# A change to a kernel

A Trainium2 kernel in raw Bass. Each change is traced through the code before it is run; then its result is given, and at the end why.

## The inputs

From the reference program:

~~~python
kernel_name = 'mk_gnn_ffn_d1_gnn_r8_a0ba56'
_drawn_inputs = setup_inputs
def setup_inputs(seed: int=0):
    np.random.seed(seed)
    _w = jnp.asarray
    def _rec_inputs():
        import jax
        import jax.numpy as jnp
        _gk = jax.random.key(seed)
        x = -6.415e-05 + 1 * jax.random.normal(jax.random.fold_in(_gk, 1), (1250, 512), jnp.float32)
        _s = jax.random.randint(jax.random.fold_in(_gk, 2), (10000,), 0, 1250, jnp.int32)
        _d = jax.random.randint(jax.random.fold_in(_gk, 3), (10000,), 0, 1250, jnp.int32)
        _loop = jnp.arange(1250, dtype=jnp.int32)
        src = jnp.concatenate([_s, _d, _loop])
        dst = jnp.concatenate([_d, _s, _loop])
        _o = jnp.argsort(dst, stable=True)
        src = src[_o]
        dst = dst[_o]
        edge_attr_512 = -8.16379e-05 + 0.999858 * jax.random.normal(jax.random.fold_in(_gk, 12), (21250, 512), jnp.float32)
        return (x, src, dst, edge_attr_512)
    x, src, dst, edge_attr_512 = _rec_inputs()
    def _L0_gnn_setup():
        import jax, jax.numpy as jnp
        import numpy as np
        N_NODES = 2500
        N_EDGES = 25000
        N_SEG = 16
        EXTENT = 32
        N_PATHS = 64
        OP_SIZE = N_SEG * EXTENT
        key = jax.random.key(seed)
        k1, k2, k3, k4, k5, k6 = jax.random.split(key, 6)
        x_nodes = jax.random.normal(k1, (N_NODES, OP_SIZE), dtype=jnp.float32)
        x_edges = jax.random.normal(k2, (N_EDGES, OP_SIZE), dtype=jnp.float32)
        path_coeffs = jax.random.normal(k3, (N_PATHS,), dtype=jnp.float32)
        src = jax.random.randint(k4, (N_EDGES,), 0, N_NODES, dtype=jnp.int64)
        dst = jax.random.randint(k5, (N_EDGES,), 0, N_NODES, dtype=jnp.int64)
        path_indices = jax.random.randint(k6, (N_PATHS, 3), 0, N_SEG, dtype=jnp.int64)
        return {'x_nodes': x_nodes, 'x_edges': x_edges, 'path_coeffs': path_coeffs, 'src': src, 'dst': dst, 'path_indices': path_indices}
    _L0_gnn_all = _L0_gnn_setup()
    _L0_gnn_in = {k: v for k, v in _L0_gnn_all.items() if k in ('path_coeffs', 'path_indices')}
    del _L0_gnn_all
    def _L0_ffn_setup():
        import jax, jax.numpy as jnp
        import numpy as np
        FP8_MAX = 448.0
        K, N = (512, 512)
        key = jax.random.key(seed)
        kx, kw = jax.random.split(key)
        x = jax.random.normal(kx, (8, 1024, K), dtype=jnp.float32)
        weight = jax.random.normal(kw, (K, N), dtype=jnp.float32) * 0.02
        return {'x': x, 'weight': weight}
    _L0_ffn_all = _L0_ffn_setup()
    _L0_ffn_in = {k: v for k, v in _L0_ffn_all.items() if k in ('weight',)}
    del _L0_ffn_all
    return {'x': x, 'src': src, 'dst': dst, 'edge_attr_512': edge_attr_512, 'L0_gnn_path_coeffs': _L0_gnn_in['path_coeffs'], 'L0_gnn_path_indices': _L0_gnn_in['path_indices'], 'L0_ffn_weight': _L0_ffn_in['weight']}
def setup_inputs(seed=0):
    import zlib
    import numpy as np
    out = dict(_drawn_inputs(seed))
    spreads = {}
    factors = {}
    for name, (base, spread) in spreads.items():
        noise = np.random.default_rng([zlib.crc32(name.encode()), seed]).standard_normal(out[name].shape)
        drawn = base * np.exp(spread * noise) if base else spread * noise
        out[name] = jnp.asarray(drawn.astype(out[name].dtype))
    for name, factor in factors.items():
        out[name] = (out[name] * factor).astype(out[name].dtype)
    return out
~~~

## The kernel

This version passes the check below. Parts that the changes do not touch are left out, as marked.

~~~python
import concourse.bass as bass
from concourse import mybir
from concourse.alu_op_type import AluOpType as ALU
from contextlib import ExitStack
NODES, EDGES, DIM, PATHS = 1250, 21250, 512, 64
SEGS, EXT = 16, 32
P = 128
QUARTERS, EIGHTH = 4, 8
QCOLS = SEGS * EIGHTH
WIN = 32
WIN_TILES, GROUP_TILES = 3, 12
GROUP_WINS = GROUP_TILES // WIN_TILES
FULL_TILES = EDGES // P
TAIL = EDGES - FULL_TILES * P
GROUPS = -(-(FULL_TILES + 1) // GROUP_TILES)
TILES = GROUPS * GROUP_TILES
WINS = TILES // WIN_TILES
PAIRS = GROUPS // 2
MAIN_TILES = 10
CHUNK = 16
CHUNKS = PATHS // CHUNK
BODY_CHUNKS = 2 * CHUNKS
AHEAD = 1
GEN_PASSES = -(-NODES // WIN)
TABLE_ROWS = NODES + WIN
NT = 10
LAST = NODES - (NT - 1) * P
HALF = NT // 2
ACT_NORMED = 7
X_CUTS = [(0, 3), (3, HALF), (HALF, 8), (8, NT)]
EARLY = NT - 1
READY = NT - 2
LAST_WINS = WINS - GROUP_WINS
STEP = 2
CHECKS = TILES + 2 * GROUP_WINS + STEP
FIRST_TILES = 3
UNITS = [(0, 1), (1, 3), (3, 5), (5, 7), (7, 9), (9, NT)]
NU = len(UNITS)
RSQRT_GUESS = float(0x5F3759DF)
RSQRT_STEPS = 3
FP8_MAX = 448.0
F32_ROUND = 1.5 * 2.0 ** 20
def gnn_ffn(nc, x, x_quarters, edges, src_t, dst_t, paths, i3_rep, coef_rep, weight_q,
            ident_c, cols_c, elem_c, out):
    fp32, bf16, i32 = mybir.dt.float32, mybir.dt.bfloat16, mybir.dt.int32
    ACT = mybir.ActivationFunctionType
    AX = mybir.AxisListType.X
    ctx = ExitStack()
    with ctx:
        def sb(name, shape, dt=fp32):
            return ctx.enter_context(nc.sbuf_tensor(name, shape, dt))
        def pb(name, shape, dt=fp32):
            return ctx.enter_context(nc.psum_tensor(name, shape, dt))
        def sem(name):
            return ctx.enter_context(nc.semaphore(name))
        xn_dram = nc.dram_tensor("xn_dram", [NODES, DIM], fp32, kind="Internal").ap()
        table = nc.dram_tensor("sum_table", [TABLE_ROWS, DIM], fp32, kind="Internal").ap()
        x1 = [sb(f"x1_{b}", [P, GROUP_TILES, DIM]) for b in range(2)]
        x2 = [sb(f"x2_{b}", [P, GROUP_TILES, DIM]) for b in range(2)]
        prod = [sb(f"prod_{s}", [P, GROUP_TILES, CHUNK, EXT]) for s in range(2)]
        distance = sb("distance", [P, GROUP_TILES, WIN])
# ... lines 62 to 65 left out
        sums_T = [sb(f"sums_T_{s}", [P, QUARTERS, P]) for s in range(2)]
        rows = [sb(f"rows_{b}", [P, DIM]) for b in range(2)]
        src_sb = sb("src_sb", [P, TILES], i32)
        dst_sb = sb("dst_sb", [P, TILES], i32)
        dst_f = sb("dst_f", [P, TILES])
        rel_near = sb("rel_near", [P, TILES])
        rel_far = sb("rel_far", [P, TILES])
        base_f = sb("base_f", [P, WINS])
# ... lines 74 to 86 left out
        i3_col = sb("i3_col", [P, CHUNKS])
        combine = sb("combine", [P, CHUNKS, QCOLS])
        ident = sb("ident", [P, P])
        ident_b = sb("ident_b", [P, P], bf16)
        cols = sb("cols", [P, P])
        elem = sb("elem", [P, 3])
        last_at = sb("last_at", [P, GROUP_WINS])
        place = sb("place", [P, P])
        ones = sb("ones", [P, P])
        zeros = sb("zeros", [P, P])
        stats = sb("stats", [P, NT, 6])
        mv = sb("mv", [P, NT, 2])
        var_e = sb("var_e", [P, NT])
        std = sb("std", [P, NT])
        inv = sb("inv", [P, NT])
        quot = sb("quot", [P, NT])
        rstd = sb("rstd", [P, NT])
        newton = sb("newton", [P, NT])
        row_sum = sb("row_sum", [P, READY])
        neg_mean = sb("neg_mean", [P, READY])
        row_squares = sb("row_squares", [P, READY])
        wq = sb("wq", [P, QUARTERS, DIM], bf16)
        mx = sb("mx", [P, 2])
        mx_tile = sb("mx_tile", [P, NT])
        shift = sb("shift", [P, NT])
        mx_all = sb("mx_all", [1, 2])
        mx_bc = sb("mx_bc", [P, 2])
        mx_inv = sb("mx_inv", [P, 2])
        scale = sb("scale", [P, 2])
        scale_inv = sb("scale_inv", [P, 2])
        out_scale = sb("out_scale", [P, 1])
        nodes0 = prod[0][:, :, :, :].rearrange("p t q e -> p (t q e)")[:, 0:NT * DIM]\
            .rearrange("p (t c) -> p t c", c=DIM)
        normed0 = prod[1][:, :, :, :].rearrange("p t q e -> p (t q e)")[:, 0:NT * DIM]\
            .rearrange("p (t c) -> p t c", c=DIM)
        w_sb, w_tmp, w_exp = (sb(name, [P, QUARTERS, DIM])[:, :, :] for name in ("w_sb", "w_tmp", "w_exp"))
        nodes1 = x1[0][:, 0:NT, :]
        y = x2[0][:, 0:NT, :]
        expo = x2[1][:, 0:NT, :]
        yq = prod[0][:, :, :, :].rearrange("p t q e -> p (t q e)")[:, 0:NT * DIM // 2]\
            .bitcast(bf16).rearrange("p (t c) -> p t c", c=DIM)
        yqT = prod[0][:, :, :, :].rearrange("p t q e -> p (t q e)")[:, NT * DIM // 2:NT * DIM]\
            .bitcast(bf16).rearrange("p (t k c) -> p t k c", k=4, c=P)
        res = normed0
# ... lines 131 to 134 left out
        turn_b = [turn[s][:, :, :].rearrange("p w c -> p (w c)").bitcast(bf16)
                  .rearrange("p (t q c) -> p t q c", t=2, q=QUARTERS) for s in range(2)]
        ffn_out = [t[:, :, :].rearrange("p a b -> p (a b)") for t in (*comb, *acc)]
        last_sums = ffn_out[0]
        s_const = sem("s_const")
        s_nodes = [sem(f"s_nodes_{i}") for i in range(len(X_CUTS))]
        s_dst = sem("s_dst")
        s_src_in = sem("s_src_in")
        s_paths = sem("s_paths")
        s_weight = sem("s_weight")
        s_init = sem("s_init")
        s_dve = sem("s_dve")
        s_var = sem("s_var")
        s_std = sem("s_std")
        s_row_sum = sem("s_row_sum")
        s_neg_mean = sem("s_neg_mean")
        s_row_squares = sem("s_row_squares")
        s_pool = sem("s_pool")
        s_ready_norm = sem("s_ready_norm")
        s_normed = sem("s_normed")
        s_normed_act = sem("s_normed_act")
        s_normed_out = sem("s_normed_out")
        s_dstf = sem("s_dstf")
        s_base = sem("s_base")
        s_outside = sem("s_outside")
        s_outside_sum = sem("s_outside_sum")
        s_flag = sem("s_flag")
        s_ready = sem("s_ready")
        s_combine = sem("s_combine")
        s_table_init = sem("s_table_init")
        s_zero = sem("s_zero")
        s_x1 = [sem(f"s_x1_{b}") for b in range(2)]
        s_x2 = [sem(f"s_x2_{b}") for b in range(2)]
        s_src = sem("s_src")
        s_rel_slot = sem("s_rel_slot")
        s_distance = sem("s_distance")
        s_onehot = [sem(f"s_onehot_{b}") for b in range(2)]
# ... lines 172 to 184 left out
        s_placed = sem("s_placed")
        s_back = [sem(f"s_back_{h}") for h in range(2)]
        s_zrow = sem("s_zrow")
        s_wmax = sem("s_wmax")
# ... lines 189 to 191 left out
        s_norm = sem("s_norm")
        s_y = sem("s_y")
        s_scale = sem("s_scale")
        s_out_scale = sem("s_out_scale")
# ... lines 196 to 204 left out
        block = ctx.enter_context(nc.Block())
        def branch_on(eng, near, far, far_end=None):
            flag = eng.alloc_register("flag")
            eng.load(flag, far_flag[0:1, 0:1])
            with eng.If_eq(flag, 0):
                near()
            with eng.Else():
                with eng.Fori(0, GEN_PASSES) as p:
                    far(p)
                if far_end is not None:
                    far_end()
            eng.nop()
        def rsqrt(eng, link, cs, fused):
            r, v, tmp = rstd[:, cs], var_e[:, cs], newton[:, cs]
            link(eng.tensor_scalar(r.bitcast(i32), v.bitcast(i32), -0.5, RSQRT_GUESS, ALU.mult, ALU.add))
            for _ in range(RSQRT_STEPS):
                if fused:
                    link(eng.scalar_tensor_tensor(out=tmp, in0=r, scalar=-0.5, in1=v, op0=ALU.mult, op1=ALU.mult))
                    link(eng.tensor_tensor(tmp, tmp, r, ALU.mult))
                    link(eng.scalar_tensor_tensor(out=r, in0=tmp, scalar=1.5, in1=r, op0=ALU.add, op1=ALU.mult))
                else:
                    link(eng.tensor_tensor(tmp, r, v, ALU.mult))
                    link(eng.tensor_tensor(tmp, tmp, r, ALU.mult))
                    link(eng.tensor_scalar(tmp, tmp, -0.5, 1.5, ALU.mult, ALU.add))
                    link(eng.tensor_tensor(r, tmp, r, ALU.mult))
        @block.sync
        def _(sp):
            sp.dma_start(dst_sb[:, :], dst_t).then_inc(s_dst, 16)
            for i, (t0, t1) in enumerate(X_CUTS):
                full = min(t1, NT - 1)
                sp.dma_start(nodes0[:, t0:full, :],
                             x[t0 * P:full * P, :].rearrange("(t p) c -> p t c", p=P)).then_inc(s_nodes[i], 16)
            sp.wait_ge(s_zrow, 1)
            sp.dma_start(nodes0[0:LAST, NT - 1, :], x[(NT - 1) * P:NODES, :]).then_inc(s_nodes[-1], 16)
            sp.dma_start(w_sb, weight_q.rearrange("q k n -> k q n")).then_inc(s_weight, 16)
            def load_first():
                for t0, t1 in ((0, FIRST_TILES), (FIRST_TILES, GROUP_TILES)):
                    if t0 > 0:
                        sp.wait_ge(s_normed_out, 16 * 3)
                    sp.dma_start(x2[0][:, t0:t1, :], edges[t0 * P:t1 * P, :].rearrange("(t p) c -> p t c", p=P))\
                        .then_inc(s_x2[0], 16)
            def load(g, b, tail=False):
                row = g * (GROUP_TILES * P)
                sp.dma_start(x2[b][:, 0:MAIN_TILES, :],
# ... lines 249 to 254 left out
                else:
                    sp.dma_start(x2[b][:, MAIN_TILES:GROUP_TILES, :],
                                 edges[EDGES - P:EDGES, :].rearrange("(o p) c -> p o c", o=1)
                                 .broadcast_to((P, 2, DIM))).then_inc(s_x2[b], 16)
            def edge_pass(n):
                sp.wait_ge(s_prod[1], n * (PAIRS * CHUNKS) + AHEAD)
                load_first()
                sp.wait_ge(s_x1[0], n * (16 * PAIRS * GROUP_TILES) + 16 * GROUP_TILES)
                load(1, 1)
                def step(it):
                    for b in range(2):
                        sp.wait_ge(s_prod[1], AHEAD + (n * PAIRS + it) * CHUNKS + (2 * b - 2))
                        load(2 * it + b, b)
                with sp.Fori(1, PAIRS - 1) as it:
                    step(it)
                for b in range(2):
                    sp.wait_ge(s_prod[1], AHEAD + (n * PAIRS + PAIRS - 1) * CHUNKS + (2 * b - 2))
                    load(GROUPS - 2 + b, b, tail=(b == 1))
            def table_ready():
                sp.dma_start(nodes1[:, 0:READY, :], table[0:READY * P, :].rearrange("(t p) c -> p t c", p=P))\
                    .then_inc(s_back[0], 16)
            def table_rest():
                for t in range(READY, NT):
                    n = min(P, NODES - t * P)
                    sp.dma_start(nodes1[0:n, t, :], table[t * P:t * P + n, :]).then_inc(s_back[1], 16)
            def near():
                edge_pass(0)
                sp.wait_ge(s_prod[1], AHEAD + (PAIRS - 1) * CHUNKS + CHUNKS // 2)
                sp.wait_ge(s_rows_free[1], AHEAD + PAIRS - 1)
                table_ready()
                sp.wait_ge(s_rows_free[0], AHEAD + PAIRS)
                table_rest()
            def far_end():
                sp.wait_ge(s_rows_free[1], AHEAD + GEN_PASSES * PAIRS)
                table_ready()
                table_rest()
            sp.wait_ge(s_flag, 1)
            branch_on(sp, near, edge_pass, far_end)
            for t in range(NT):
                sp.wait_ge(s_res, t + 1)
                n = P if t < NT - 1 else LAST
                sp.dma_start(out[t * P:t * P + n, :], res[0:n, t, :]).then_inc(s_out, 16)
            sp.wait_ge(s_out, 16 * NT)
        @block.gpsimd
        def _(pool):
            def take_wait():
                pool.sem_inc(s_waited_pool, 1)
            def indices(g, b):
                nc.gpsimd.tensor_copy(src_slot[b][:, :], src_sb[:, bass.ds(g * GROUP_TILES, GROUP_TILES)])\
                    .then_inc(s_src, 1)
            def gather(n, it, b):
                pool.wait_ge(s_src, (n * PAIRS + it) * 2 + (b + 1))
                take_wait()
                for t in range(GROUP_TILES):
                    nc.gpsimd.indirect_dma_start(
                        out=x1[b][:, t, :], out_offset=None, in_=xn_dram,
                        in_offset=bass.IndirectOffsetOnAxis(ap=src_slot[b][:, t:t + 1], axis=0))\
                        .then_inc(s_x1[b], 16)
            def add_rows(n, it, b, row_of, regs, steps=((0,), (1,), (2,), (3,))):
                pool.load(regs, row_of[0:1, bass.ds((2 * it + b) * GROUP_WINS, GROUP_WINS)])
                k = n * PAIRS + it
                pool.wait_ge(s_table_init, 16 * 2)
                pool.wait_ge(s_rows[b], AHEAD + k + 1)
                added = 0
                for step in steps:
                    for w in step:
                        row = pool.snap(regs[w], min_val=0, max_val=TABLE_ROWS - WIN)
                        pool.dma_start(table[bass.ds(row, WIN), :], rows[b][w * WIN:(w + 1) * WIN, :],
                                       accum_op=ALU.add).then_inc(s_added[b], 16)
                    added += len(step)
                    pool.wait_ge(s_added[b], k * (16 * GROUP_WINS) + 16 * added)
                    if added < GROUP_WINS:
                        take_wait()
                pool.sem_inc(s_rows_free[b], 1)
            chain = [0]
            def link(ins):
                chain[0] += 1
                ins.then_inc(s_pool, 1)
                pool.wait_ge(s_pool, chain[0])
            def ready_norm():
                ready = slice(0, READY)
                first = chain[0]
                pool.wait_ge(s_row_squares, READY)
                link(nc.gpsimd.tensor_scalar(var_e[:, ready], row_squares[:, :], 1.0 / DIM, 1e-5, ALU.mult, ALU.add))
                rsqrt(nc.gpsimd, link, ready, fused=False)
                nc.gpsimd.tensor_tensor(shift[:, ready], neg_mean[:, :], rstd[:, ready], ALU.mult)\
                    .then_inc(s_ready_norm, 1)
                chain[0] = first
            def edge_pass(n, row_of, regs):
                for b in range(2):
                    indices(b, b)
                    gather(n, 0, b)
                with pool.Fori(1, PAIRS) as it:
                    for b in range(2):
                        k = n * PAIRS + it
                        pool.wait_ge(s_prod[1], AHEAD + k * CHUNKS + (2 * b - 2))
                        take_wait()
                        indices(2 * it + b, b)
                        gather(n, it, b)
                        add_rows(n, it - 1, b, row_of, regs)
            for b in range(2):
                pool.sem_inc(s_rows_free[b], AHEAD)
            nc.gpsimd.memset(zeros[:, :], 0.0).then_inc(s_zero, 1)
            nc.gpsimd.memset(row_far_f[:, :], 0.0).then_inc(s_far, 1)
            pool.wait_ge(s_far, 1)
            nc.gpsimd.tensor_copy(row_far[:, :], row_far_f[:, :]).then_inc(s_far, 1)
            pool.wait_ge(s_src_in, 16)
            pool.wait_ge(s_flag, 1)
            pool.wait_ge(s_far, 2)
            pool.wait_ge(s_normed_out, 16 * 3)
            regs = [pool.alloc_register(f"row_{w}") for w in range(GROUP_WINS)]
            def near():
                edge_pass(0, row_near, regs)
                add_rows(0, PAIRS - 1, 0, row_near, regs, steps=((0, 2), (1, 3)))
                ready_norm()
            def far(p):
                pool.wait_ge(s_ready, 1)
                edge_pass(p, row_far, regs)
                for b in range(2):
                    add_rows(p, PAIRS - 1, b, row_far, regs)
                nc.gpsimd.tensor_scalar(rel_far[:, :], rel_far[:, :], float(-WIN), None, ALU.add).then_inc(s_far, 1)
                nc.gpsimd.tensor_scalar(row_far_f[:, :], row_far_f[:, :], float(WIN), None, ALU.add)\
                    .then_inc(s_far, 1)
                pool.wait_ge(s_far, p * 3 + 4)
                take_wait()
                nc.gpsimd.tensor_copy(row_far[:, :], row_far_f[:, :]).then_inc(s_far, 1)
                pool.wait_ge(s_far, p * 3 + 5)
            branch_on(pool, near, far, ready_norm)
        @block.vector
        def _(dve):
            chain = [0]
            def link(ins):
                chain[0] += 1
                ins.then_inc(s_dve, 1)
                dve.wait_ge(s_dve, chain[0])
            def layer_stats(nodes, t0, t1, landed=(), root=False):
                tiles = range(t0, t1)
                first = chain[0]
                for t in tiles:
                    if t in landed:
                        dve.wait_ge(*landed[t])
                    chain[0] += 1
                    nc.vector.bn_stats(stats[:, t, :], nodes[:, t, :]).then_inc(s_dve, 1)
                for i, t in enumerate(tiles):
                    dve.wait_ge(s_dve, first + i + 1)
                    chain[0] += 1
                    nc.vector.bn_aggr(mv[:, t, :], stats[:, t, :]).then_inc(s_dve, 1)
                dve.wait_ge(s_dve, chain[0])
                var = nc.vector.tensor_scalar(var_e[:, t0:t1], mv[:, t0:t1, 1], 1e-5, None, ALU.add)
                if root:
                    var.then_inc(s_var, 1)
                else:
                    link(var)
            def rstd_of(t0, t1, k):
                cs = slice(t0, t1)
                dve.wait_ge(s_std, k)
                link(nc.vector.reciprocal(inv[:, cs], std[:, cs]))
                link(nc.vector.tensor_tensor(quot[:, cs], var_e[:, cs], inv[:, cs], ALU.mult))
                link(nc.vector.tensor_tensor(quot[:, cs], quot[:, cs], std[:, cs], ALU.add))
                link(nc.vector.tensor_scalar(quot[:, cs], quot[:, cs], 0.5, None, ALU.mult))
                link(nc.vector.reciprocal(rstd[:, cs], quot[:, cs]))
            def shift_of(t0, t1):
                nc.vector.scalar_tensor_tensor(out=shift[:, t0:t1], in0=mv[:, t0:t1, 0], scalar=-1.0,
                                               in1=rstd[:, t0:t1], op0=ALU.mult, op1=ALU.mult).then_inc(s_norm, 1)
            def fp8_scale(k):
                link(nc.vector.tensor_scalar(mx_bc[:, k:k + 1], small[:, k:k + 1], 1e-12, None, ALU.max))
                link(nc.vector.reciprocal(mx_inv[:, k:k + 1], mx_bc[:, k:k + 1]))
                nc.vector.tensor_scalar(scale[:, k:k + 1], mx_inv[:, k:k + 1], FP8_MAX, None, ALU.mult)\
                    .then_inc(s_scale, 1)
                dve.wait_ge(s_scale, 2 - k)
                link(nc.vector.reciprocal(scale_inv[:, k:k + 1], scale[:, k:k + 1]))
            def weight_to_fp8():
                link(nc.vector.tensor_scalar(w_tmp, w_sb, scale[:, 1:2], FP8_MAX, ALU.mult, ALU.min))
                link(nc.vector.tensor_scalar(w_tmp, w_tmp, -FP8_MAX, None, ALU.max))
                link(nc.vector.tensor_scalar(w_exp.bitcast(i32), w_tmp.bitcast(i32), 0x7F800000, None,
                                             ALU.bitwise_and))
                link(nc.vector.tensor_scalar(w_exp, w_exp, 2.0 ** -6, F32_ROUND, ALU.max, ALU.mult))
                link(nc.vector.tensor_tensor(w_tmp, w_tmp, w_exp, ALU.add))
                nc.vector.tensor_tensor(wq[:, :, :], w_tmp, w_exp, ALU.subtract).then_inc(s_wmax, 1)
            for s in range(2):
                dve.sem_inc(s_prod[s], AHEAD)
# ... lines 436 to 486 left out
            for w in range(GROUP_WINS):
                ps = slice(w * WIN, (w + 1) * WIN)
                last = nc.vector.tensor_scalar(place[ps, :], cols[ps, :], last_at[ps, w:w + 1], None, ALU.is_equal)
            last.then_inc(s_place, 1)
# ... lines 491 to 493 left out
            nc.vector.tensor_reduce(mx[:, 1:2], w_sb.rearrange("p a b -> p (a b)"), AX, ALU.max,
                                    apply_absolute_value=True).then_inc(s_wmax, 1)
            dve.wait_ge(s_mxT, 1)
            nc.vector.reduce_max(mx_all[:, 1:2], small[0:1, 128:256], AX).then_inc(s_mx1, 1)
# ... lines 498 to 502 left out
            def load_paths(c):
                for h in range(2):
                    dve.load(regs[16 * h:16 * h + 16], packed[0:1, c * CHUNK + 16 * h:c * CHUNK + 16 * h + 16])
            def group(k, b, tiles=GROUP_TILES):
# ... lines 507 to 509 left out
                for c in range(CHUNKS):
                    s = c % 2
                    dve.wait_ge(s_scattered[s], AHEAD + k * CHUNKS + (2 * b + c // 2))
                    for q in range(CHUNK):
                        r = regs[(c % 2) * CHUNK + q]
                        dve.reg_alu(ra, r, 0xFFFF, ALU.bitwise_and)
                        dve.reg_alu(rb, r, 16, ALU.logical_shift_right)
                        a = dve.snap(ra, min_val=0, max_val=DIM - EXT)
                        bb = dve.snap(rb, min_val=0, max_val=DIM - EXT)
                        last = nc.vector.tensor_tensor(prod[s][:, 0:tiles, q, :], x1[b][:, 0:tiles, bass.ds(a, EXT)],
                                                       x2[b][:, 0:tiles, bass.ds(bb, EXT)], ALU.mult)
                    last.then_inc(s_prod[s], 1)
                    if c == 1:
                        load_paths(2)
            def edge_pass(n):
                with dve.Fori(0, PAIRS - 1) as it:
                    for b in range(2):
                        group(n * PAIRS + it, b)
                group(n * PAIRS + (PAIRS - 1), 0)
                group(n * PAIRS + (PAIRS - 1), 1, GROUP_TILES - 1)
            branch_on(dve, lambda: edge_pass(0), edge_pass)
            def row_max(t, n):
                chain[0] += 1
                nc.vector.tensor_reduce(mx_tile[0:n, t:t + 1], y[0:n, t, :], AX, ALU.max,
                                        apply_absolute_value=True).then_inc(s_dve, 1)
            def own_tile(t, n):
                layer_stats(nodes1, t, t + 1)
                rsqrt(nc.vector, link, slice(t, t + 1), fused=True)
                link(nc.vector.tensor_scalar(y[:, t, :], nodes1[:, t, :], mv[:, t, 0:1], rstd[:, t:t + 1],
                                             ALU.subtract, ALU.mult))
                row_max(t, n)
            for t in range(READY):
                dve.wait_ge(s_y, t + 1)
                row_max(t, P)
            dve.wait_ge(s_back[1], 16 * (NT - READY))
            own_tile(READY, P)
            dve.wait_ge(s_placed, 1)
            link(nc.vector.tensor_tensor(nodes1[0:LAST, NT - 1, :], nodes1[0:LAST, NT - 1, :], last_sums[0:LAST, :],
                                         ALU.add))
            own_tile(NT - 1, LAST)
            dve.wait_ge(s_dve, chain[0])
            nc.vector.reduce_max(mx[:, 0:1], mx_tile[:, :], AX).then_inc(s_wmax, 1)
            dve.wait_ge(s_mxT, 2)
            nc.vector.reduce_max(mx_all[:, 0:1], small[0:1, 128:256], AX).then_inc(s_mx1, 1)
            dve.wait_ge(s_mxb, 2)
            fp8_scale(0)
            nc.vector.scalar_tensor_tensor(out=out_scale[:, :], in0=scale_inv[:, 0:1], scalar=-1.0,
                                           in1=scale_inv[:, 1:2], op0=ALU.mult, op1=ALU.mult).then_inc(s_out_scale, 1)
            dve.wait_ge(s_out_scale, 1)
            def exponents(i):
                ts = slice(*UNITS[i])
                dve.wait_ge(s_v, i + 1)
                nc.vector.tensor_scalar(expo[:, ts, :].bitcast(i32), y[:, ts, :].bitcast(i32), 0x7F800000, None,
                                        ALU.bitwise_and).then_inc(s_expo, 1)
            def round_unit(i):
                ts = slice(*UNITS[i])
                dve.wait_ge(s_magic, i + 1)
                link(nc.vector.scalar_tensor_tensor(out=y[:, ts, :], in0=expo[:, ts, :], scalar=F32_ROUND * 2.0 ** -6,
                                                    in1=y[:, ts, :], op0=ALU.max, op1=ALU.add))
                link(nc.vector.scalar_tensor_tensor(out=yq[:, ts, :], in0=expo[:, ts, :], scalar=F32_ROUND * 2.0 ** -6,
                                                    in1=y[:, ts, :], op0=ALU.max, op1=ALU.subtract))
                nc.vector.tensor_scalar(yq[:, ts, :], yq[:, ts, :], FP8_MAX, -FP8_MAX, ALU.min, ALU.max)\
                    .then_inc(s_yq, 1)
            def results(i):
                for t in range(*UNITS[i]):
                    dve.wait_ge(s_mm, t + 1)
                    nc.vector.scalar_tensor_tensor(out=res[:, t, :], in0=ffn_out[t % 4], scalar=out_scale[:, 0:1],
                                                   in1=nodes1[:, t, :], op0=ALU.mult, op1=ALU.add).then_inc(s_res, 1)
            exponents(0)
            for i in range(NU):
# ... lines 580 to 587 left out
        def _(act):
# ... lines 589 to 594 left out
            act.dma_start(coef_sb[:, :], coef_rep).then_inc(s_paths, 16)
            def roots(k, t0, t1):
                act.wait_ge(s_var, k)
                cs = slice(t0, t1)
                nc.scalar.activation(std[:, cs], var_e[:, cs], ACT.Sqrt).then_inc(s_std, 1)
            def scaled_and_shifted(out, nodes, t):
                return nc.scalar.activation(out[:, t, :], nodes[:, t, :], ACT.Identity, bias=shift[:, t:t + 1],
                                            scale=rstd[:, t:t + 1])
            for h, t1 in enumerate((HALF, ACT_NORMED)):
                roots(h + 1, h * HALF, (h + 1) * HALF)
                act.wait_ge(s_norm, h + 1)
                for t in range(h * HALF, t1):
                    scaled_and_shifted(normed0, nodes0, t).then_inc(s_normed_act, 1)
                act.wait_ge(s_normed_act, t1)
                if h == 0:
                    act.dma_start(xn_dram[0:HALF * P, :].rearrange("(t p) c -> p t c", p=P),
                                  normed0[:, 0:HALF, :]).then_inc(s_normed_out, 16)
            act.wait_ge(s_normed, 1)
            act.dma_start(xn_dram[HALF * P:(NT - 1) * P, :].rearrange("(t p) c -> p t c", p=P),
                          normed0[:, HALF:NT - 1, :]).then_inc(s_normed_out, 16)
            act.dma_start(xn_dram[(NT - 1) * P:NODES, :], normed0[0:LAST, NT - 1, :]).then_inc(s_normed_out, 16)
            act.wait_ge(s_zero, 1)
            act.wait_ge(s_x1[0], 16 * GROUP_TILES)
# ... lines 618 to 623 left out
            def take_wait():
                act.sem_inc(s_waited_act, 1)
            def windows(rel, k, it, b):
                g = 2 * it + b
                nc.scalar.activation(rel_slot[:, :], rel[:, bass.ds(g * GROUP_TILES, GROUP_TILES)], ACT.Copy)\
                    .then_inc(s_rel_slot, 1)
                act.wait_ge(s_rel_slot, 2 * k + b + 1)
                take_wait()
                for t in range(GROUP_TILES):
                    nc.scalar.activation(distance[:, t, :], cols[:, 0:WIN], ACT.Abs, bias=rel_slot[:, t:t + 1],
                                         scale=-1.0).then_inc(s_distance, 1)
                act.wait_ge(s_distance, (2 * k + b + 1) * GROUP_TILES)
                take_wait()
                nc.scalar.activation(onehot[b][:, :, :], distance[:, :, :], ACT.Relu, bias=1.0, scale=-1.0)\
                    .then_inc(s_onehot[b], 1)
            def body(rel, k, it, last=False, between=()):
                for c in range(BODY_CHUNKS + 1):
                    s = c % 2
                    if c >= 1:
                        act.wait_ge(s_turned[1 - s], k * CHUNKS + ((c - 1) // 2 + 1))
                        nc.scalar.activation(sums_T[1 - s][:, :, :], turn[1 - s][:, :, :], ACT.Copy)\
                            .then_inc(s_sums_T[1 - s], 1)
                    if c < BODY_CHUNKS:
                        act.wait_ge(s_scattered[s], AHEAD + k * CHUNKS + (c // 2 + 1))
                        nc.scalar.activation(sums[s][:, :, :], acc[s][:, :, :], ACT.Copy).then_inc(s_sums[s], 1)
                    if c in (CHUNKS, 2 * CHUNKS):
                        b = c // CHUNKS - 1
                        act.wait_ge(s_combined[b], k + 1)
                        act.wait_ge(s_rows_free[b], AHEAD + k)
                        nc.scalar.activation(rows[b][:, :], comb[b][:, :, :].rearrange("p q c -> p (q c)"),
                                             ACT.Copy).then_inc(s_rows[b], 1)
                    if c == 1:
                        windows(rel, k, it, 1)
                    if c == CHUNKS + 1 and not last:
                        windows(rel, k + 1, it + 1, 0)
                    if c in between:
                        between[c]()
            def means():
                act.wait_ge(s_back[0], 16)
                for t in range(READY):
                    nc.scalar.activation(y[:, t, :], nodes1[:, t, :], ACT.Copy, accum_out=row_sum[:, t:t + 1])\
                        .then_inc(s_row_sum, 1)
                act.wait_ge(s_row_sum, READY)
                nc.scalar.activation(neg_mean[:, :], row_sum[:, :], ACT.Copy, scale=-1.0 / DIM).then_inc(s_neg_mean, 1)
            def squares(t0, t1):
                act.wait_ge(s_neg_mean, 1)
                for t in range(t0, t1):
                    nc.scalar.activation(y[:, t, :], nodes1[:, t, :], ACT.Square, bias=neg_mean[:, t:t + 1],
                                         accum_out=row_squares[:, t:t + 1]).then_inc(s_row_squares, 1)
            def ready_tiles():
                act.wait_ge(s_ready_norm, 1)
                for t in range(READY):
                    scaled_and_shifted(y, nodes1, t).then_inc(s_y, 1)
            def edge_pass(rel, n, between=()):
                windows(rel, n * PAIRS, 0, 0)
                with act.Fori(0, PAIRS - 1) as it:
                    body(rel, n * PAIRS + it, it)
                body(rel, n * PAIRS + (PAIRS - 1), PAIRS - 1, last=True, between=between)
            def near():
                edge_pass(rel_near, 0, {CHUNKS - 1: means,
                                        CHUNKS: lambda: squares(0, READY // 2),
                                        CHUNKS + 1: lambda: squares(READY // 2, READY),
                                        CHUNKS + 2: ready_tiles})
            def far(p):
                act.wait_ge(s_far, p * 3 + 2)
                take_wait()
                edge_pass(rel_far, p)
            def far_end():
                means()
                squares(0, READY)
                ready_tiles()
            act.wait_ge(s_ready, 1)
            branch_on(act, near, far, far_end)
            def scaled(i):
                ts = slice(*UNITS[i])
                nc.scalar.activation(y[:, ts, :], y[:, ts, :], ACT.Copy, scale=scale[:, 0:1]).then_inc(s_v, 1)
            def magic(i):
                ts = slice(*UNITS[i])
                act.wait_ge(s_expo, i + 1)
                nc.scalar.activation(expo[:, ts, :], expo[:, ts, :], ACT.Copy, scale=F32_ROUND).then_inc(s_magic, 1)
            def turned(i):
                act.wait_ge(s_yT, i + 1)
                t0, t1 = UNITS[i]
                nc.scalar.activation(yqT[:, t0:t1, :, :], turn_b[i % 2][:, 0:t1 - t0, :, :], ACT.Copy)\
                    .then_inc(s_yTc, 1)
            act.wait_ge(s_scale, 2)
            scaled(0)
            scaled(1)
            for i in range(NU):
# ... lines 713 to 719 left out
        def _(pe):
            for s in range(2):
                pe.sem_inc(s_scattered[s], AHEAD)
            pe.wait_ge(s_dstf, 1)
            nc.tensor.matmul(small[:, 0:WINS], ones[0:1, :], dst_f[0:1, 0:TILES:WIN_TILES], start=True, stop=True)\
                .then_inc(s_base, 1)
            pe.wait_ge(s_outside, 1)
            nc.tensor.matmul(small[0:1, 64:65], outside_n[:, :], ones[:, 0:1], start=True, stop=True)\
                .then_inc(s_outside_sum, 1)
            pe.wait_ge(s_const, 16 * 3)
            def spread_max(k, n):
                pe.wait_ge(s_wmax, n)
                nc.tensor.transpose(small[0:1, 128:256], mx[:, k:k + 1], ident[:, :]).then_inc(s_mxT, 1)
                pe.wait_ge(s_mx1, 2 - k)
                nc.tensor.matmul(small[:, k:k + 1], ones[0:1, :], mx_all[0:1, k:k + 1], start=True, stop=True)\
                    .then_inc(s_mxb, 1)
            pe.wait_ge(s_flag, 1)
# ... lines 737 to 753 left out
            def turn_chunk(k, c):
                s = c % 2
                pe.wait_ge(s_sums[s], AHEAD + k * CHUNKS + (c // 2 + 1))
                pe.wait_ge(s_sums_T[s], AHEAD + k * CHUNKS + c // 2)
                for q in range(QUARTERS):
                    last = nc.tensor.transpose(turn[s][:, q, :], sums[s][:, q, :], ident[:, :])
                last.then_inc(s_turned[s], 1)
            def combine_chunk(k, c):
                s, b, cc = c % 2, c // CHUNKS, c % CHUNKS
                pe.wait_ge(s_sums_T[s], AHEAD + k * CHUNKS + (c // 2 + 1))
                if cc == 0:
                    pe.wait_ge(s_rows[b], AHEAD + k)
                for q in range(QUARTERS):
                    last = nc.tensor.matmul(comb[b][:, q, :], sums_T[s][:, q, :], combine[:, cc, :],
                                            start=(cc == 0 and q == 0), stop=(cc == CHUNKS - 1),
                                            skip_group_check=True)
                if cc == CHUNKS - 1:
                    last.then_inc(s_combined[b], 1)
            def edge_pass(n):
                with pe.Fori(0, PAIRS) as it:
                    k = n * PAIRS + it
                    for c in range(BODY_CHUNKS + 1):
                        if c >= 1:
                            turn_chunk(k, c - 1)
                        if c < BODY_CHUNKS:
                            scatter(k, c // CHUNKS, c % CHUNKS)
                        if c >= 1:
                            combine_chunk(k, c - 1)
            def near():
                edge_pass(0)
                pe.wait_ge(s_rows[1], AHEAD + PAIRS)
                pe.wait_ge(s_place, 1)
                nc.tensor.matmul(last_sums, place[:, :], rows[1][:, :], start=True, stop=True).then_inc(s_placed, 1)
            def far_end():
                pe.wait_ge(s_zero, 1)
                pe.wait_ge(s_rows[1], AHEAD + GEN_PASSES * PAIRS)
                nc.tensor.matmul(last_sums, zeros[:, :], zeros[:, 0:1].broadcast_to((P, DIM)), start=True, stop=True)\
                    .then_inc(s_placed, 1)
# ... lines 792 to 811 left out
def kernel(x, src, dst, edge_attr_512, L0_gnn_path_coeffs, L0_gnn_path_indices, L0_ffn_weight):
# ... lines 813 to 820 left out
    arrays = {
# ... lines 822 to 832 left out
        "cols_c": np.tile(np.arange(P, dtype=np.float32), (P, 1)),
# ... lines 834 to 837 left out
    aps = {k: nc.dram_tensor(k, a.shape, mybir.dt.from_np(a.dtype), kind="ExternalInput").ap()
           for k, a in arrays.items()}
    out = nc.dram_tensor("out", (NODES, DIM), mybir.dt.float32, kind="ExternalOutput").ap()
# ... lines 841 to 845 left out
~~~

## The check

Each version is built for the chip and then run in the instruction-level simulator with its race detector on. The run must end, and the outputs must be finite and agree with the reference within bounds. A version can fail by a data race, a semaphore race, a deadlock, NaN or inf, wrong values, a read of memory that it has not written, or a refusal by the build. The simulator fills memory that was never written with NaN and refuses most reads of bytes that still belong to an earlier tile.

## Change 1, to the kernel above

~~~diff
--- before.py
+++ after.py
@@ -36,6 +36,7 @@
 FIRST_TILES = 3
 UNITS = [(0, 1), (1, 3), (3, 5), (5, 7), (7, 9), (9, NT)]
 NU = len(UNITS)
+ACT_READY = READY - 2
 RSQRT_GUESS = float(0x5F3759DF)
 RSQRT_STEPS = 3
 FP8_MAX = 448.0
@@ -102,9 +103,9 @@
         quot = sb("quot", [P, NT])
         rstd = sb("rstd", [P, NT])
         newton = sb("newton", [P, NT])
-        row_sum = sb("row_sum", [P, READY])
-        neg_mean = sb("neg_mean", [P, READY])
-        row_squares = sb("row_squares", [P, READY])
+        row_sum = sb("row_sum", [P, EARLY])
+        neg_mean = sb("neg_mean", [P, EARLY])
+        row_squares = sb("row_squares", [P, EARLY])
         wq = sb("wq", [P, QUARTERS, DIM], bf16)
         mx = sb("mx", [P, 2])
         mx_tile = sb("mx_tile", [P, NT])
@@ -150,7 +151,7 @@
         s_neg_mean = sem("s_neg_mean")
         s_row_squares = sem("s_row_squares")
         s_pool = sem("s_pool")
-        s_ready_norm = sem("s_ready_norm")
+        s_early_norm = sem("s_early_norm")
         s_normed = sem("s_normed")
         s_normed_act = sem("s_normed_act")
         s_normed_out = sem("s_normed_out")
@@ -331,15 +332,15 @@
                 chain[0] += 1
                 ins.then_inc(s_pool, 1)
                 pool.wait_ge(s_pool, chain[0])
-            def ready_norm():
-                ready = slice(0, READY)
-                first = chain[0]
-                pool.wait_ge(s_row_squares, READY)
-                link(nc.gpsimd.tensor_scalar(var_e[:, ready], row_squares[:, :], 1.0 / DIM, 1e-5, ALU.mult, ALU.add))
-                rsqrt(nc.gpsimd, link, ready, fused=False)
-                nc.gpsimd.tensor_tensor(shift[:, ready], neg_mean[:, :], rstd[:, ready], ALU.mult)\
-                    .then_inc(s_ready_norm, 1)
-                chain[0] = first
+            def early_norms():
+                for t0, t1 in ((0, READY), (READY, EARLY)):
+                    pool.wait_ge(s_row_squares, t1)
+                    link(nc.gpsimd.tensor_scalar(var_e[:, t0:t1], row_squares[:, t0:t1], 1.0 / DIM, 1e-5,
+                                                 ALU.mult, ALU.add))
+                    rsqrt(nc.gpsimd, link, slice(t0, t1), fused=False)
+                    nc.gpsimd.tensor_tensor(shift[:, t0:t1], neg_mean[:, t0:t1], rstd[:, t0:t1], ALU.mult)\
+                        .then_inc(s_early_norm, 1)
+                chain[0] = 0
             def edge_pass(n, row_of, regs):
                 for b in range(2):
                     indices(b, b)
@@ -366,7 +367,7 @@
             def near():
                 edge_pass(0, row_near, regs)
                 add_rows(0, PAIRS - 1, 0, row_near, regs, steps=((0, 2), (1, 3)))
-                ready_norm()
+                early_norms()
             def far(p):
                 pool.wait_ge(s_ready, 1)
                 edge_pass(p, row_far, regs)
@@ -379,7 +380,7 @@
                 take_wait()
                 nc.gpsimd.tensor_copy(row_far[:, :], row_far_f[:, :]).then_inc(s_far, 1)
                 pool.wait_ge(s_far, p * 3 + 5)
-            branch_on(pool, near, far, ready_norm)
+            branch_on(pool, near, far, early_norms)
         @block.vector
         def _(dve):
             chain = [0]
@@ -532,21 +533,29 @@
                 chain[0] += 1
                 nc.vector.tensor_reduce(mx_tile[0:n, t:t + 1], y[0:n, t, :], AX, ALU.max,
                                         apply_absolute_value=True).then_inc(s_dve, 1)
-            def own_tile(t, n):
-                layer_stats(nodes1, t, t + 1)
-                rsqrt(nc.vector, link, slice(t, t + 1), fused=True)
-                link(nc.vector.tensor_scalar(y[:, t, :], nodes1[:, t, :], mv[:, t, 0:1], rstd[:, t:t + 1],
-                                             ALU.subtract, ALU.mult))
-                row_max(t, n)
-            for t in range(READY):
+            dve.wait_ge(s_early_norm, 1)
+            for t in range(ACT_READY, READY):
+                chain[0] += 1
+                nc.vector.tensor_scalar(y[:, t, :], nodes1[:, t, :], rstd[:, t:t + 1], shift[:, t:t + 1],
+                                        ALU.mult, ALU.add).then_inc(s_dve, 1)
+            own = chain[0]
+            for t in range(ACT_READY):
+                if t == ACT_READY // 2:
+                    dve.wait_ge(s_dve, own)
+                    for t1 in range(ACT_READY, READY):
+                        row_max(t1, P)
                 dve.wait_ge(s_y, t + 1)
                 row_max(t, P)
-            dve.wait_ge(s_back[1], 16 * (NT - READY))
-            own_tile(READY, P)
             dve.wait_ge(s_placed, 1)
             link(nc.vector.tensor_tensor(nodes1[0:LAST, NT - 1, :], nodes1[0:LAST, NT - 1, :], last_sums[0:LAST, :],
                                          ALU.add))
-            own_tile(NT - 1, LAST)
+            layer_stats(nodes1, EARLY, NT)
+            rsqrt(nc.vector, link, slice(EARLY, NT), fused=True)
+            link(nc.vector.tensor_scalar(y[:, EARLY, :], nodes1[:, EARLY, :], mv[:, EARLY, 0:1],
+                                         rstd[:, EARLY:NT], ALU.subtract, ALU.mult))
+            row_max(EARLY, LAST)
+            dve.wait_ge(s_y, ACT_READY + 1)
+            row_max(READY, P)
             dve.wait_ge(s_dve, chain[0])
             nc.vector.reduce_max(mx[:, 0:1], mx_tile[:, :], AX).then_inc(s_wmax, 1)
             dve.wait_ge(s_mxT, 2)
@@ -658,40 +667,54 @@
                         windows(rel, k + 1, it + 1, 0)
                     if c in between:
                         between[c]()
-            def means():
-                act.wait_ge(s_back[0], 16)
-                for t in range(READY):
+            def means(t0, t1):
+                for t in range(t0, t1):
                     nc.scalar.activation(y[:, t, :], nodes1[:, t, :], ACT.Copy, accum_out=row_sum[:, t:t + 1])\
                         .then_inc(s_row_sum, 1)
-                act.wait_ge(s_row_sum, READY)
-                nc.scalar.activation(neg_mean[:, :], row_sum[:, :], ACT.Copy, scale=-1.0 / DIM).then_inc(s_neg_mean, 1)
+                act.wait_ge(s_row_sum, t1)
+                nc.scalar.activation(neg_mean[:, t0:t1], row_sum[:, t0:t1], ACT.Copy, scale=-1.0 / DIM)\
+                    .then_inc(s_neg_mean, 1)
             def squares(t0, t1):
-                act.wait_ge(s_neg_mean, 1)
+                act.wait_ge(s_neg_mean, 1 if t1 <= READY else 2)
                 for t in range(t0, t1):
                     nc.scalar.activation(y[:, t, :], nodes1[:, t, :], ACT.Square, bias=neg_mean[:, t:t + 1],
                                          accum_out=row_squares[:, t:t + 1]).then_inc(s_row_squares, 1)
-            def ready_tiles():
-                act.wait_ge(s_ready_norm, 1)
-                for t in range(READY):
+            def early_tiles(t0, t1):
+                act.wait_ge(s_early_norm, 1 if t1 <= READY else 2)
+                for t in range(t0, t1):
                     scaled_and_shifted(y, nodes1, t).then_inc(s_y, 1)
+            def stats_ready():
+                act.wait_ge(s_back[0], 16)
+                means(0, READY)
+            def stats_rest():
+                act.wait_ge(s_back[1], 16 * (NT - READY))
+                means(READY, EARLY)
+                squares(READY, EARLY)
             def edge_pass(rel, n, between=()):
                 windows(rel, n * PAIRS, 0, 0)
                 with act.Fori(0, PAIRS - 1) as it:
                     body(rel, n * PAIRS + it, it)
                 body(rel, n * PAIRS + (PAIRS - 1), PAIRS - 1, last=True, between=between)
             def near():
-                edge_pass(rel_near, 0, {CHUNKS - 1: means,
+                def behind_sixth():
+                    stats_rest()
+                    early_tiles(0, ACT_READY - 1)
+                edge_pass(rel_near, 0, {CHUNKS - 1: stats_ready,
                                         CHUNKS: lambda: squares(0, READY // 2),
                                         CHUNKS + 1: lambda: squares(READY // 2, READY),
-                                        CHUNKS + 2: ready_tiles})
+                                        CHUNKS + 2: behind_sixth,
+                                        CHUNKS + 3: lambda: early_tiles(ACT_READY - 1, ACT_READY)})
+                early_tiles(READY, EARLY)
             def far(p):
                 act.wait_ge(s_far, p * 3 + 2)
                 take_wait()
                 edge_pass(rel_far, p)
             def far_end():
-                means()
+                stats_ready()
                 squares(0, READY)
-                ready_tiles()
+                stats_rest()
+                early_tiles(0, ACT_READY)
+                early_tiles(READY, EARLY)
             act.wait_ge(s_ready, 1)
             branch_on(act, near, far, far_end)
             def scaled(i):
~~~

### Trace

1. The hunks in order.
 - Constants: `ACT_READY = READY - 2` = 6, with READY 8, EARLY 9, NT 10.
 - `row_sum`, `neg_mean` and `row_squares` grow from 8 to 9 fp32 columns.
 - `s_ready_norm` becomes `s_early_norm`.
 - Pool: `early_norms` works on columns 0:8, then 8:9, with one increment each, in both branches.
 - DVE: y tiles 6 and 7 are normalised there; tile 8's `own_tile` and the wait on `s_back[1]` go; tile 9 keeps its own statistics; the maximum of tile 8 comes last, behind `s_y` 7.
 - ACT: `means(t0, t1)`, `squares`, `early_tiles`, `stats_ready`, `stats_rest`; new placement in `near` and `far_end`.

2. Space and names. The three buffers grow by 4 bytes per partition each, 12 bytes before any padding. The total cannot be formed, because several allocations are left out. The semaphore is renamed one for one, and every printed use has the new name.

3. Pool counts. One call of `rsqrt(..., fused=False)` makes 1 + 3*4 = 13 linked instructions minus none, and the `var_e` link adds one, so a pass has 14. The first pass waits on `s_pool` 1..14, the second on 15..28. Then `chain[0] = 0`. Is 0 the right value to restore? No other printed Pool instruction uses `link`, so `first` was 0 as well. The near and far traces each begin at 1, and only one branch runs. The values hold.

4. Pool inputs. The first pass waits for `s_row_squares` 8 and reads `row_squares[:, 0:8]`. The second waits for 9 and reads 8:9. ACT supplies squares(0,4), (4,8), (8,9): 4, 8, 9 increments. `neg_mean[:, 8:9]` is written before `squares(READY, EARLY)` passes its wait for `s_neg_mean` 2, so it is complete before `s_row_squares` 9. ACT may write column 8 of these buffers while Pool reads 0:8, but the bytes are disjoint.

5. Old users of column 8. Pool now writes `var_e`, `rstd`, `newton` and `shift` column 8. Could a first-layer reader remain? Pool waits for `s_normed_out` 48 first. ACT issues the last two of those stores after `s_normed` 1, DVE's signal for its first-layer work, and after its own `roots` and activations. The lines raising `s_normed` are left out. The later `s_row_squares` wait also lies behind the whole edge pass, which needs DVE products. No reader is left.

6. ACT, last body of `near`, CHUNKS = 4. c=3: `stats_ready` waits for `s_back[0]` 16, does eight Copies, waits for `s_row_sum` 8, and brings `s_neg_mean` to 1. c=4: `rows[0]`, then squares 0..3. c=5: squares 4..7. c=6: `stats_rest` waits for `s_back[1]` 32, Copy on tile 8, `s_row_sum` 9, `s_neg_mean` 2, Square on tile 8, `s_row_squares` 9, then early tiles 0..4. c=7: tile 5. c=8: `rows[1]`. After the body: tile 8.

7. Can c=6 deadlock? `s_back[1]` needs SP past `s_rows_free[0] >= AHEAD + PAIRS`. Pool raises that after `add_rows(0, PAIRS - 1, 0)`, which needs the `rows[0]` copy ACT issued at c=4. SP's earlier wait on `s_rows_free[1]` asks for PAIRS-1 adds, already behind. Nothing in this path needs ACT's c=7 or c=8. `s_early_norm` 1 needs only the squares of c=5. At the end, `s_early_norm` 2 needs the Square of c=6. No cycle. `rows[1]` at c=8 then releases `s_placed`, which DVE awaits, while no earlier ACT wait depends on that.

8. Is tile 8 complete when loaded so early? The old code normalised it on `s_back[1]` alone, before adding `last_sums`, and `last_sums` is added only to tile 9. The load and its gate are the same, so the value is the same row data; its variance now comes from centred squares over DIM with 1e-5, as for tiles 0..7.

9. y tile 8 lies in `x2[0]`. May ACT write it while DVE still reads edge data there? At c=3 ACT has waited for scatter of chunk 3 of b=0; the scatter body is left out, but `s_back[0]` and `s_back[1]` also stand behind SP's `s_prod[1]` wait at AHEAD + (PAIRS-1)*CHUNKS + 2. That is two odd chunks of b=0, so the last product of group b=0 is done. Safe. Copy, Square and the final Identity on tile 8 are ordered by `s_row_sum` 9 with `s_neg_mean` 2, and by `s_row_squares` 9 with `s_early_norm` 2.

10. DVE tiles 6 and 7. `dve.wait_ge(s_early_norm, 1)` follows Pool's wait for all eight Squares, so ACT's scratch writes of y 6 and 7 are finished, and `nodes1` landed through `s_back[0]`. ACT's early tiles cover 0..5 and 8, never 6 or 7. Operands are SBUF fp32 with two fp32 [P, 1] pointers; the Trainium skill's Vector page asks that both share a dtype, which holds. The result nodes*rstd + neg_mean*rstd matches ACT's form.

11. DVE chain. With chain C before, `own` = C+2. row_max 0, 1, 2 take C+3..C+5. At t=3 the wait is for C+2, then row_max 6 and 7. Can a later increment satisfy it early? All increments are DVE's own, and the skill's PSUM page gives that queue as strict FIFO, so the first two tile writes account for C+2. That closes the read after write on y 6 and 7.

12. The removed wait on `s_back[1]`. DVE reads and rewrites `nodes1[0:LAST, 9, :]`. Who proves that the tile landed? DVE passed `s_y` 6. ACT raises `s_y` only in early tiles, and in `near` those follow `stats_rest`, whose first line waits for `s_back[1]` 32, both DMAs in full. In `far_end`, `stats_rest` also precedes `early_tiles(0, ACT_READY)`. So even `s_y` 1 implies the landing. The order holds in both branches, transitively through ACT.

13. Tile 9. `layer_stats(nodes1, 9, 10)` writes stats, mv and `var_e` column 9, `rsqrt` writes `rstd` and `newton` column 9, while Pool may work on column 8: disjoint bytes. Partitions 98..127 hold gathered rows of `x1[0]`, already written data. `row_max(EARLY, LAST)` follows a link on y.

14. The last maximum. `s_y` totals 6 + 1 = 7, and DVE waits for `ACT_READY + 1` = 7 before `row_max(8, P)`. All ten `mx_tile` columns are written: 0..5, 6, 7, 9, 8. `wait_ge(s_dve, chain[0])` covers them before the reduction. `scaled` on ACT starts only after `s_scale` 2, downstream of it. No printed line waits for `s_y` 8; lines 713 to 719 and 580 to 587 are left out.

15. Weighing. No fault was found. The riskiest access is DVE's update of `nodes1` tile 9 with its direct wait removed; it is closed by `act.wait_ge(s_back[1], 16 * (NT - READY))` ahead of the first `s_y` increment. Next is the new ACT wait at c=6, which needs nothing of ACT later than the c=4 copy. Step 3's count is confirmed: 1 guess plus 12 steps is 13, plus `var_e` is 14. The forecast is a pass.

Verdict before the run: it passes the check (chance of passing: 90 in 100).

### Result

The version passed the check.

## Why change 1 passed

A near version failed with a data race:

~~~text
RaceCondition: Single-core race (core 0)
READ(x2_0) without proper synchronization with prior op WRITE(x2_0) which is DVE instruction #982, but this READ is only synchronized with DVE instructions through #981.
Prior Instruction I-9144 : DVE TensorScalarPtr wait:S[s_early_norm]>=1 out=[dt.float32@x2_0_set+3072:[[6144, 128], [1, 512]]] in=[dt.float32@x1_0_set+3072:[[6144, 128], [1, 512]], dt.float32@rstd_set+6:[[10, 128], [1, 1]], dt.float32@shift_set+6:[[10, 128], [1, 1]]] op0=AluOpType.mult reverse0=False op1=AluOpType.add reverse1=False apply_transpose=False is_tensor_scalar_addr=False is_scalar_tensor_tensor=False is_tensor_tensor_scan=False negate_second_output=False  update:S[s_dve]++1
[cut]
~~~

From that version to this one:

~~~diff
--- before.py
+++ after.py
@@ -539,11 +539,12 @@
                 nc.vector.tensor_scalar(y[:, t, :], nodes1[:, t, :], rstd[:, t:t + 1], shift[:, t:t + 1],
                                         ALU.mult, ALU.add).then_inc(s_dve, 1)
+            own = chain[0]
             for t in range(ACT_READY):
+                if t == ACT_READY // 2:
+                    dve.wait_ge(s_dve, own)
+                    for t1 in range(ACT_READY, READY):
+                        row_max(t1, P)
                 dve.wait_ge(s_y, t + 1)
                 row_max(t, P)
-            for t in range(ACT_READY, READY):
-                row_max(t, P)
-            dve.wait_ge(s_y, ACT_READY + 1)
-            row_max(READY, P)
             dve.wait_ge(s_placed, 1)
             link(nc.vector.tensor_tensor(nodes1[0:LAST, NT - 1, :], nodes1[0:LAST, NT - 1, :], last_sums[0:LAST, :],
@@ -554,4 +555,6 @@
                                          rstd[:, EARLY:NT], ALU.subtract, ALU.mult))
             row_max(EARLY, LAST)
+            dve.wait_ge(s_y, ACT_READY + 1)
+            row_max(READY, P)
             dve.wait_ge(s_dve, chain[0])
             nc.vector.reduce_max(mx[:, 0:1], mx_tile[:, :], AX).then_inc(s_wmax, 1)
@@ -696,11 +699,10 @@
                 def behind_sixth():
                     stats_rest()
-                    early_tiles(0, ACT_READY // 2)
+                    early_tiles(0, ACT_READY - 1)
                 edge_pass(rel_near, 0, {CHUNKS - 1: stats_ready,
                                         CHUNKS: lambda: squares(0, READY // 2),
                                         CHUNKS + 1: lambda: squares(READY // 2, READY),
                                         CHUNKS + 2: behind_sixth,
-                                        CHUNKS + 3: lambda: early_tiles(ACT_READY // 2, ACT_READY // 2 + 1)})
-                early_tiles(ACT_READY // 2 + 1, ACT_READY)
+                                        CHUNKS + 3: lambda: early_tiles(ACT_READY - 1, ACT_READY)})
                 early_tiles(READY, EARLY)
             def far(p):
~~~

The weakest point is a read after write on one engine. DVE now writes y tiles 6 and 7 itself with `nc.vector.tensor_scalar(y[:, t, :], ...).then_inc(s_dve, 1)`, and `row_max(t1, P)` reads them later. `dve.wait_ge(s_dve, own)`, with `own` two above the earlier count, stands in front of both reads.

The near version had no such wait. After six maxima held by `s_y`, it ran `row_max(t, P)` on tiles 6 and 7. `s_y` counts ACT's tiles only, and ACT waits for nothing that DVE signals after its writes of tiles 6 and 7, so it proves nothing about those two writes. The message names the write at `x2_0_set+3072`, which is 6*512, tile 6, DVE instruction #982; the reader is synchronised only through #981. The reader's own line is cut, so it is likely `row_max` of tile 6.

The deciding rule comes from the message: a later read on the same engine needs a wait or an explicit drain that covers the write. In the kernel before the change, ACT wrote these tiles and `dve.wait_ge(s_y, t + 1)` covered each read. Tile 8 is covered by `dve.wait_ge(s_y, ACT_READY + 1)`, and tile 9's removed landing wait by `act.wait_ge(s_back[1], 16 * (NT - READY))` before the first `s_y` increment.

On a chip. No chip run of this version is shown, and a pass in the simulator leaves that open.

The trace in hindsight. The forecast was right. Step 11 decided it: it placed the wait for C+2 before the reads of tiles 6 and 7. The near run confirms that this wait is needed.

One step is false. Step 7 says "`s_early_norm` 1 needs only the squares of c=5". The wait for 8 counts four squares from c=4 and four from c=5, and Pool reaches it only after `add_rows(0, PAIRS - 1, 0, ...)`, which needs `rows[0]`. Both are issued before c=6, so no cycle arises.

Step 9 rested partly on the left-out scatter body, and step 5 on the left-out lines that raise `s_normed`. The pass settles the doubt about the removed `s_back[1]` wait for the branch that the inputs take; the other branch is not shown as run.

To carry over. When work moves from another engine onto the engine that later reads its result, check that the read stands behind a wait that covers the new writer's write, or an explicit drain; the old wait on the other engine's count may no longer cover those tiles.
